# A change to a kernel

A Trainium2 kernel in raw Bass. Each change is traced through the code before it is run; then its result is given, and at the end why.

## The inputs

From the reference program:

~~~python
kernel_name = 'mk_gnn_resnorm_d2_gnn_r8_7746ac'
_drawn_inputs = setup_inputs
def setup_inputs(seed: int=0):
    np.random.seed(seed)
    _w = jnp.asarray
    def _rec_inputs():
        import jax
        import jax.numpy as jnp
        _gk = jax.random.key(seed)
        x = -0.0002117 + 1 * jax.random.normal(jax.random.fold_in(_gk, 1), (12500, 256), jnp.float32)
        src = jax.random.randint(jax.random.fold_in(_gk, 2), (200000,), 0, 12500, jnp.int32)
        dst = jax.random.randint(jax.random.fold_in(_gk, 3), (200000,), 0, 12500, jnp.int32)
        _o = jnp.argsort(dst, stable=True)
        src = src[_o]
        dst = dst[_o]
        return (x, src, dst)
    x, src, dst = _rec_inputs()
    def _L0_gnn_setup():
        import jax, jax.numpy as jnp
        import numpy as np
        N, D_DIM, K, R = (12500, 256, 4, 16)
        E_RAND = 200000
        ETA, LAM, C = (0.5, 0.1, 0.5)
        key = jax.random.key(seed)
        k1, k2, k3, k4 = jax.random.split(key, 4)
        Z = jax.random.normal(k1, (N, D_DIM), jnp.float32)
        U = jax.random.normal(k2, (K, D_DIM, R), jnp.float32) / np.float32(np.sqrt(D_DIM))
        Dmat = jax.random.normal(k3, (D_DIM, D_DIM), jnp.float32) / np.float32(np.sqrt(D_DIM))
        head_w = jnp.ones((K,), jnp.float32) / K
        rnd = jax.random.randint(k4, (2, E_RAND), 0, N)
        loops = jnp.stack([jnp.arange(N), jnp.arange(N)])
        edge_index = jnp.concatenate([rnd, loops], axis=1)
        return {'Z': Z, 'U': U, 'Dmat': Dmat, 'head_w': head_w, 'edge_index': edge_index}
    _L0_gnn_all = _L0_gnn_setup()
    _L0_gnn_in = {k: v for k, v in _L0_gnn_all.items() if k in ('U', 'Dmat', 'head_w')}
    del _L0_gnn_all
    def _L1_gnn_setup():
        import jax, jax.numpy as jnp
        import numpy as np
        N, IN_CH, HEADS, OUT_CH, E = (6250, 256, 4, 64, 100000)
        key = jax.random.key(seed)
        k1, k2, k3, k4, k5 = jax.random.split(key, 5)
        x = jax.random.normal(k1, (N, IN_CH), dtype=jnp.float32)
        edge_index = jax.random.randint(k2, (2, E), 0, N, dtype=jnp.int64)
        bw = float(np.sqrt(6.0 / (IN_CH + HEADS * OUT_CH)))
        ba = float(np.sqrt(6.0 / (HEADS + OUT_CH)))
        weight = jax.random.uniform(k3, (IN_CH, HEADS * OUT_CH), jnp.float32, -bw, bw)
        attn_l = jax.random.uniform(k4, (HEADS, OUT_CH), jnp.float32, -ba, ba)
        attn_r = jax.random.uniform(k5, (HEADS, OUT_CH), jnp.float32, -ba, ba)
        return {'x': x, 'edge_index': edge_index, 'weight': weight, 'attn_l': attn_l, 'attn_r': attn_r}
    _L1_gnn_all = _L1_gnn_setup()
    _L1_gnn_in = {k: v for k, v in _L1_gnn_all.items() if k in ('weight', 'attn_l', 'attn_r')}
    del _L1_gnn_all
    return {'x': x, 'src': src, 'dst': dst, 'L0_gnn_U': _L0_gnn_in['U'], 'L0_gnn_Dmat': _L0_gnn_in['Dmat'], 'L0_gnn_head_w': _L0_gnn_in['head_w'], 'L1_gnn_weight': _L1_gnn_in['weight'], 'L1_gnn_attn_l': _L1_gnn_in['attn_l'], 'L1_gnn_attn_r': _L1_gnn_in['attn_r']}
def setup_inputs(seed=0):
    import zlib
    import numpy as np
    out = dict(_drawn_inputs(seed))
    spreads = {'L0_gnn_head_w': (0.25, 0.6)}
    factors = {'L0_gnn_U': 2.913}
    for name, (base, spread) in spreads.items():
        noise = np.random.default_rng([zlib.crc32(name.encode()), seed]).standard_normal(out[name].shape)
        drawn = base * np.exp(spread * noise) if base else spread * noise
        out[name] = jnp.asarray(drawn.astype(out[name].dtype))
    for name, factor in factors.items():
        out[name] = (out[name] * factor).astype(out[name].dtype)
    return out
~~~

## The kernel

This version passes the check below. Parts that the changes do not touch are left out, as marked.

~~~python
from contextlib import ExitStack
import numpy as np
import concourse.bass as bass
from concourse import mybir
from concourse.alu_op_type import AluOpType as ALU
F32 = mybir.dt.float32
I32 = mybir.dt.int32
BF16 = mybir.dt.bfloat16
ACT = mybir.ActivationFunctionType
AX_X = mybir.AxisListType.X
P = 128
N = 12500
E = 200000
D = 256
DC = D // P
K, R = 4, 16
KR = K * R
H, O = 4, 64
HO = H * O
NT = -(-N // P)
ET = -(-E // P)
LASTN = N - (NT - 1) * P
B = 32
S = -(-(ET + NT) // P) * P
SG = S // P
NB = S // B
G = 8
NG = B // G
Q = 4
NSPARE = 4
ZP = 3
AW = KR + K
XW = HO + H
WW = XW + H
NEG = -1e30
PAD = P * (NT + 2)
ETA, LAM, EPS = 0.5, 0.1, 1e-5
T7 = 7
NG7 = NT // T7
HALVES = ((0, 4), (4, T7))
YT = 2
NY = NT // YT
ADDED_BY_PE = (0, 2, 4, 6)
YB = 4
XB = 6
L1_GROUPS = tuple((n, min(n + 7, NT - 7)) for n in range(0, NT - 7, 7)) + ((NT - 7, NT - 3), (NT - 3, NT))
NL1 = len(L1_GROUPS)
SCAN_PARTS = tuple((c, min(c + 6, AW)) for c in range(0, AW, 6))
assert NT % YT == 0 and NY == NB - 3 and G == 2 * Q
assert NG7 // 2 == 7 and NT % (2 * T7) == 0 and S % (2 * B) == 0 and ET + NT <= S and E % P in (0, 64)
def spread(ap, axis, n):
    shape = list(ap.shape)
    shape[axis] = n
    return ap.broadcast_to(shape)
class Count:
    def __init__(self):
        self.base, self.n, self.i, self.per = 0, 0, None, 0
    def loop(self, i, per):
        self.base, self.n, self.i, self.per = self.base + self.n, 0, i, per
    def end(self, trips):
        assert self.n == self.per, (self.n, self.per)
        self.base, self.n, self.i, self.per = self.base + self.per * trips, 0, None, 0
    def next(self):
        self.n += 1
        return self.base + self.n + (self.i * self.per if self.i is not None else 0)
def program(nc, x, src, dst, u, dmat, head_w, weight, attn_l, attn_r, out):
    ctx = ExitStack()
    with ctx:
        def sb(name, shape, dt=F32):
            return ctx.enter_context(nc.sbuf_tensor(name, shape, dt))
        def sem(name):
            return ctx.enter_context(nc.semaphore(name))
        dst_rows = nc.dram_tensor("dst_rows", (S, P), I32).ap()
        src_rows = nc.dram_tensor("src_rows", (S, P), I32).ap()
        reset_rows = nc.dram_tensor("reset_rows", (S, P), F32).ap()
        z_table = nc.dram_tensor("z_table", (NT * P, KR), F32).ap()
        xmz_table = nc.dram_tensor("xmz_table", (NT * P, D), F32).ap()
        x1_table = nc.dram_tensor("x1_table", (NT * P, D), F32).ap()
        arena = sb("arena", [P, NT * D])
        at = [0]
        def part(width):
            a = arena[:, at[0]:at[0] + width]
            at[0] += width
            assert at[0] <= NT * D
            return a
# ... lines 86 to 94 left out
        sums = part(AW * (B + 1)).rearrange("p (c j) -> p c j", c=AW)
# ... lines 96 to 106 left out
        acc = sb("acc", [P, NT + 1 + NSPARE, AW])
# ... lines 108 to 119 left out
        arow = tspace[32:33, :]
# ... lines 121 to 157 left out
        keepf = xin_flat[:, 0:AW * (B + 1)].rearrange("p (c j) -> p c j", c=AW)
        xat = [AW * (B + 1)]
        def xpart(width):
            a = xin_flat[:, xat[0]:xat[0] + width]
            xat[0] += width
            assert xat[0] <= 2 * T7 * D
            return a
        prod = xpart(G * KR).rearrange("p (j c) -> p j c", j=G)
        fwd0, fwd, rev0, rev, xexp, eexp = [xpart(P) for _ in range(6)]
        xTb_flat = xTb[:, :, :, :].rearrange("p h t d -> p (h t d)")
        state = xTb_flat[:, 0:AW * (B + 1)].rearrange("p (c j) -> p c j", c=AW)
        yat = AW * (B + 1)
        resets = xTb_flat[:, yat:yat + 2 * (P + 1)].rearrange("p (h e) -> p h e", h=2)
        yat += 2 * (P + 1)
        logits = xTb_flat[:, yat:yat + 2 * P].rearrange("p (h q) -> p h q", h=2)
        dspace = sb("dspace", [P, 2, YT, D])
        dm, gs = dspace[:, 0], dspace[:, 1]
        gT = dspace[:, :, :, :].rearrange("p h t d -> p h (t d)")
        ur = sb("ur", [P, DC, K, R])
        wur = sb("wur", [P, DC, K, R])
        wx = sb("wx", [P, DC, WW])
        attn = sb("attn", [1, 2 * HO])
# ... lines 180 to 197 left out
        psum = [ctx.enter_context(nc.psum_tensor(f"bank{i}", [P, 512], F32)) for i in range(8)]
# ... lines 199 to 210 left out
        v_step = sem("v_step")
# ... lines 212 to 225 left out
        heads_ready, heads_row = sem("heads_ready"), sem("heads_row")
        back_ready, back_col = sem("back_ready"), sem("back_col")
        x_ready, e_ready, ratio_ready, et_ready = sem("x_ready"), sem("e_ready"), sem("ratio_ready"), sem("et_ready")
        z_parts, scale_ready = sem("z_parts"), sem("scale_ready")
        weighted, hi_ready, rest_ready, mid_ready, parts_ready = (
            sem("weighted"), sem("hi_ready"), sem("rest_ready"), sem("mid_ready"), sem("parts_ready"))
        sums_ps, sums_copied, keep_ready, scan_done, state_stored = (
            sem("sums_ps"), sem("sums_copied"), sem("keep_ready"), sem("scan_done"), sem("state_stored"))
        keeprow_ready = sem("keeprow_ready")
        resets_in = [sem(f"resets_in{h}") for h in range(2)]
        xe_in, x_last_in, xe_ps, xe_copied = sem("xe_in"), sem("x_last_in"), sem("xe_ps"), sem("xe_copied")
        xmz_ps, xmz_copied, xmz_out = sem("xmz_ps"), sem("xmz_copied"), sem("xmz_out")
        xmz_in = [sem(f"xmz_in{i}") for i in range(XB)]
        x2_in = [sem(f"x2_in{i}") for i in range(NG7)]
        rec_ready, agn_ready, aT_ps, aT_ready, y_ps, y_summed, y_added = (
            sem("rec_ready"), sem("agn_ready"), sem("aT_ps"), sem("aT_ready"), sem("y_ps"), sem("y_summed"), sem("y_added"))
        var_ready, rstd_ready, nb_ready, x1_ready = sem("var_ready"), sem("rstd_ready"), sem("nb_ready"), sem("x1_ready")
        table_out = sem("table_out")
        rows_in = [[sem(f"rows_in{h}{t}") for t in range(T7)] for h in range(2)]
# ... lines 245 to 247 left out
            sem("var2_ready"), sem("rstd2_ready"), sem("nb2_ready"), sem("out_ready"))
        out_sent = [sem(f"out_sent{i}") for i in range(2)]
        FULL = E // P
        HALF = E - FULL * P
        G12 = (SG - 1) * P
        def rows_of(table, t, n):
            return table[bass.ds(t * P, n * P), :].rearrange("(t p) c -> p t c", p=P)
        def summed_by_dve(n):
            return sum(t % T7 not in ADDED_BY_PE for t in range(n + 1))
        block = ctx.enter_context(nc.Block())
        @block.sync
        def _(sp):
            sp.wait_ge(pads_set, 1)
            for e, tile in ((dst, dst_sb), (src, src_sb)):
                sp.dma_start(tile[:, 0:SG - 1, :], e[0:G12 * P].rearrange("(g p e) -> p g e", p=P, e=P)).then_inc(edges_in, 16)
                sp.dma_start(tile[0:FULL - G12, SG - 1, :], e[G12 * P:FULL * P].rearrange("(p e) -> p e", e=P)).then_inc(edges_in, 16)
                sp.dma_start(tile[FULL - G12:FULL - G12 + 1, SG - 1, 0:HALF], e[FULL * P:E].rearrange("(p e) -> p e", p=1)).then_inc(edges_in, 16)
            for c in range(DC):
                sp.dma_start(ur[:, c, :, :], u[:, c * P:(c + 1) * P, :].rearrange("k p r -> p k r")).then_inc(u_in, 16)
            def load_x(buf, g, signal):
                if type(g) is int and g == NG7 - 1:
                    sp.dma_start(xin[:, buf, 0:T7 - 1, :], rows_of(x, g * T7, T7 - 1)).then_inc(signal[buf], 16)
                    sp.dma_start(xin[0:LASTN, buf, T7 - 1, :], x[N - LASTN:N, :]).then_inc(signal[buf], 16)
                else:
                    sp.dma_start(xin[:, buf, :, :], rows_of(x, g * T7, T7)).then_inc(signal[buf], 16)
# ... lines 273 to 282 left out
            def next_x(g, h):
                sp.wait_ge(xt_ps, T7 * (g + 1))
                load_x(h, g + 2, x_in)
            def z_to_table(g):
                sp.wait_ge(zf_copied, 2 * (g + 1))
                sp.dma_start(rows_of(z_table, g * T7, T7), zf[:, bass.ds(g * T7, T7), :]).then_inc(z_out, 16)
            next_x(0, 0)
            next_x(1, 1)
# ... lines 291 to 303 left out
            def load_resets(b, h):
                sp.dma_start(resets[:, h, 0:P], spread(reset_rows[bass.ds(b * B, B), :].rearrange("j (a e) -> j a e", a=1), 1, K)
                             ).then_inc(resets_in[h], 16)
# ... lines 307 to 309 left out
            def load_tiles(n):
                if type(n) is int and n == NY - 1:
                    sp.dma_start(dspace[0:LASTN, 0, YT - 1, :], x[N - LASTN:N, :]).then_inc(x_last_in, 16)
                    sp.wait_ge(x_last_in, 16)
                    sp.dma_start(dspace[:, 0, 0:YT - 1, :], rows_of(x, n * YT, YT - 1)).then_inc(xe_in, 16)
                else:
                    sp.dma_start(dspace[:, 0, :, :], rows_of(x, n * YT, YT)).then_inc(xe_in, 16)
            def turn(b, h, store, load):
                sp.wait_ge(x_ready, b - 1)
                load_resets(b, h)
                if store:
                    sp.wait_ge(xmz_copied, b - 1)
                    sp.dma_start(rows_of(xmz_table, (b - 2) * YT, YT), xmz.rearrange("p (t d) -> p t d", t=YT)).then_inc(xmz_out, 16)
                if load:
                    load_tiles(b - 1)
# ... lines 325 to 331 left out
            def load_rows(g):
                if g == NG7 - 1:
                    sp.dma_start(x1[:, g * T7:NT - 1, :], rows_of(x, g * T7, T7 - 1)).then_inc(x2_in[g], 16)
                    sp.dma_start(x1[0:LASTN, NT - 1, :], x[N - LASTN:N, :]).then_inc(x2_in[g], 16)
                else:
                    sp.dma_start(x1[:, g * T7:(g + 1) * T7, :], rows_of(x, g * T7, T7)).then_inc(x2_in[g], 16)
            def load_xmz(g):
                sp.dma_start(xmz_buf[g % XB], rows_of(xmz_table, g * T7, T7)).then_inc(xmz_in[g % XB], 16)
            sp.wait_ge(zd_ready, NG * NB)
            sp.wait_ge(logits_ready, NB)
            for g in range(5):
                load_rows(g)
            sp.wait_ge(xmz_out, 16 * NY)
            sp.wait_ge(sums_ps, (B // Q) * NB)
            for g in range(2):
                load_xmz(g)
            sp.wait_ge(parts_ready, NG * NB)
            for g in range(5, 8):
                load_rows(g)
            sp.wait_ge(scan_done, NB)
            for g in range(2, 4):
                load_xmz(g)
            for g in range(8, NG7):
                load_rows(g)
            sp.wait_ge(state_stored, S)
            for g in range(4, XB):
                load_xmz(g)
            for g in range(NG7):
                if g + XB < NG7:
                    sp.wait_ge(y_added, (g + 1) * T7)
                    load_xmz(g + XB)
                sp.wait_ge(x1_ready, (g + 1) * T7)
                sp.dma_start(rows_of(x1_table, g * T7, T7), x1[:, g * T7:(g + 1) * T7, :]).then_inc(table_out, 16)
            for g, (n0, n1) in enumerate(L1_GROUPS):
# ... lines 366 to 374 left out
        def _(pool):
            nc.gpsimd.iota(iota_i[:, :], [[1, P]], base=0, channel_multiplier=0).then_inc(iotas, 1)
            nc.gpsimd.iota(stepno_i[:, :], [[P, SG]], base=0, channel_multiplier=1).then_inc(iotas, 1)
            pool.wait_ge(iotas, 2)
            nc.gpsimd.iota(arow, [[0, S // NSPARE], [1, NSPARE]], base=NT + 1, channel_multiplier=0).then_inc(iotas, 1)
            pool.wait_ge(walk_ready, 1)
            pool.wait_ge(rows_out, 32)
            for table, tile in ((dst_rows, dst_step), (src_rows, src_step)):
                for g in range(SG):
                    pool.indirect_dma_start(tile[:, g, :], None, table,
                                            bass.IndirectOffsetOnAxis(ap=istep_i[:, g:g + 1], axis=0)).then_inc(tiles_gathered, 16)
            pool.wait_ge(z_out, 16 * NG7)
            def gather_block(h, free):
                for g in range(NG):
                    if free is not None:
                        pool.wait_ge(parts_ready, free + g + 1)
                        nc.gpsimd.nop(nofuse=True)
                    for j in range(g * G, (g + 1) * G):
                        pool.indirect_dma_start(zs[:, h, j, 0:KR], None, z_table,
                                                bass.IndirectOffsetOnAxis(ap=sidx[:, h, j:j + 1], axis=0)).then_inc(gathered[h][g], 16)
            for b in range(2):
                pool.wait_ge(idx_ready, b + 1)
                gather_block(b, None)
            with nc.gpsimd.Fori(1, NB // 2) as i:
                for h in range(2):
                    pool.wait_ge(idx_ready, 2 * i + h + 1)
                    nc.gpsimd.nop(nofuse=True)
                    gather_block(h, (2 * i + h - 2) * NG)
            b = NB - 2
            pool.wait_ge(scan_done, b + 1)
            pool.wait_ge(state_stored, B * b)
            for g in range(NG):
                _, tiles = nc.values_load_multi_w_load_instructions(
                    arow[0:1, b * B + g * G:b * B + (g + 1) * G], engines=[mybir.EngineType.Pool], min_val=0, max_val=NT + NSPARE,
                    skip_runtime_bounds_check_because="the vector engine has clamped the node tile")
                for u in range(g * G, (g + 1) * G):
                    if u >= NSPARE:
                        pool.wait_ge(state_stored, B * b + u - NSPARE + 1)
                    nc.gpsimd.tensor_copy(acc[:, bass.ds(tiles[u % G], 1), :].rearrange("p a c -> p (a c)"), state[:, :, 1 + u]
                                          ).then_inc(state_stored, 1)
            for g in range(NG7):
                pool.wait_ge(rec_ready, 1 if g < 2 else 2)
                a = acc[:, g * T7:(g + 1) * T7, 0:KR].rearrange("p t (k r) -> p t k r", r=R)
                nc.gpsimd.tensor_tensor(a, a, spread(rec[:, g * T7:(g + 1) * T7, :].rearrange("p t (k a) -> p t k a", a=1), 3, R),
                                        ALU.mult).then_inc(agn_ready, 1)
            pool.wait_ge(table_out, 16 * NG7)
            for n in range(NT):
                h, t = n // T7 % 2, n % T7
                if n >= 2 * T7:
                    pool.wait_ge(gT_ps, n - 2 * T7 + 1)
                pool.indirect_dma_start(xin[:, h, t, :], None, x1_table,
                                        bass.IndirectOffsetOnAxis(ap=src1[:, n:n + 1], axis=0)).then_inc(rows_in[h][t], 16)
                pool.indirect_dma_start(xTb[:, h, t, :], None, x1_table,
                                        bass.IndirectOffsetOnAxis(ap=dst1[:, n:n + 1], axis=0)).then_inc(rows_in[h][t], 16)
        @block.vector
        def _(dve):
            vn = Count()
            PERIOD_STEPS = 3 + 9 + 3
            V = nc.vector
# ... lines 434 to 587 left out
            for s in range(2):
                for half in range(2):
                    ts = slice(half * NT // 2, (half + 1) * NT // 2)
                    dve.wait_ge(z_parts, 2 * s + half + 1)
                    to = zf[:, ts, :] if s == 0 else z3[:, ts, ZP - 1, :]
                    V.tensor_tensor(to, zf[:, ts, :], z3[:, ts, s, :], ALU.subtract).then_inc(z_rest, 1)
            def copy_indices(b, h):
                V.tensor_copy(didx[:, h, :], dslot[:, bass.ds(b * B, B)]).then_inc(v_step, 1)
                dve.wait_ge(v_step, vn.next())
            def make_onehot(b, h, g, reused):
                if reused and g == 0:
                    dve.wait_ge(sums_ps, (b - 1) * (B // Q))
                for j in range(g * G, (g + 1) * G):
                    last = V.tensor_scalar(onehot[:, h, j, :], iota_b[:, :], didx[:, h, j:j + 1], None, ALU.is_equal)
                last.then_inc(onehot_ready, 1)
            def head_products(b, h, g, uses):
                dve.wait_ge(zd_ready, NG * b + g + 1)
                dve.wait_ge(gathered[h][g], 16 * G * uses)
                V.tensor_tensor(prod[:, :, :], zs[:, h, g * G:(g + 1) * G, 0:KR],
                                zd_ps[g % 2][:, :].rearrange("p (j c) -> p j c", j=G), ALU.mult).then_inc(zd_used, 1)
                dve.wait_ge(zd_used, NG * b + g + 1)
                last = V.tensor_reduce(logits[:, h, g * G * K:(g + 1) * G * K], prod[:, :, :].rearrange("p j (k r) -> p (j k) r", r=R),
                                       AX_X, ALU.add)
                if g == NG - 1:
                    last.then_inc(logits_ready, 1)
                else:
                    last.then_inc(v_step, 1)
                    dve.wait_ge(v_step, vn.next())
            def copy_next_indices(b, h):
                V.tensor_copy(sidx[:, h, :], sslot[:, bass.ds(b * B, B)]).then_inc(idx_ready, 1)
            def by_head(row, k):
                return row.rearrange("a (j k) -> a j k", k=K)[:, :, k]
            def scan_steps(b, first, last=False):
                dve.wait_ge(keep_ready, b + 1)
                for c0, c1, r in ((0, KR, R), (KR, AW, 1)):
                    k1 = keepf[:, c0:c1, 1].rearrange("p (k r) -> p k r", r=r)
                    f = fac[:, :].rearrange("p (k a) -> p k a", a=1)
                    scaled = V.scalar_tensor_tensor(k1, spread(f, 2, r) if r > 1 else f, 1.0, k1, ALU.add, ALU.mult)
                scaled.then_inc(v_step, 1)
                dve.wait_ge(v_step, vn.next())
                dve.wait_ge(sums_copied, (b + 1) * (B // Q))
                if not first:
                    dve.wait_ge(state_stored, B * b)
                for c0, c1 in SCAN_PARTS:
                    part_done = V.tensor_tensor_scan(state[:, c0:c1, :].rearrange("p c j -> p (c j)"), keepf[:, c0:c1, :].rearrange("p c j -> p (c j)"),
                                                     sums[:, c0:c1, :].rearrange("p c j -> p (c j)"), 0.0, ALU.mult, ALU.add)
                part_done.then_inc(scan_done, 1)
                if not last:
                    dve.wait_ge(scan_done, b + 1)
                    V.tensor_copy(sums[:, :, 0], state[:, :, B]).then_inc(v_step, 1)
                    dve.wait_ge(v_step, vn.next())
            def period(b, h, uses, reused=True, more_idx=True, more=True):
                first = type(b) is int and b == 0
                rs = resets[:, h, :]
                rs_rev = rs[:, P:0:-1]
                def next_onehot(g):
                    if more:
                        make_onehot(b + 1, 1 - h, g, reused)
                for g in range(NG):
                    if not more and g == NG - 1:
                        scan_steps(b - 1, False)
                    head_products(b, h, g, uses)
                if more_idx:
                    copy_next_indices(b + 2, h)
                dve.wait_ge(resets_in[h], 16 * uses)
                V.tensor_reduce(inmin[:, :], rs[:, 1:P], AX_X, ALU.min)
                dve.wait_ge(lt_ready, b + 1)
                V.tensor_tensor_scan(fwd0, rs[:, 0:P], mid_ps[:, 0:P], NEG, ALU.add, ALU.max).then_inc(ends_ready, 1)
                if more:
                    copy_indices(b + 1, 1 - h)
# ... lines 658 to 662 left out
                V.tensor_tensor(rmin[0:1, :], rows[0:1, 1, :], rows[0:1, 2, :], ALU.min)
                V.tensor_tensor(rnext[0:1, 0:P - K], rows[0:1, 1, 0:P - K], rows[0:1, 2, K:P], ALU.add).then_inc(v_step, 1)
                dve.wait_ge(v_step, vn.next())
                for k in range(K):
# ... lines 667 to 672 left out
                dve.wait_ge(v_step, vn.next())
                V.tensor_tensor_scan(fwd, rs[:, 0:P], mid_ps[:, 0:P], ccol[:, :], ALU.add, ALU.max).then_inc(v_step, 1)
                dve.wait_ge(v_step, vn.next())
                V.tensor_tensor_scan(rev0[:, ::-1], rs_rev, fwd[:, ::-1], NEG, ALU.add, ALU.max).then_inc(heads_ready, 1)
                next_onehot(2)
                dve.wait_ge(heads_row, b + 1)
# ... lines 679 to 690 left out
                dve.wait_ge(v_step, vn.next())
                V.tensor_tensor_scan(rev[:, ::-1], rs_rev, fwd[:, ::-1], dcol[:, :], ALU.add, ALU.max).then_inc(v_step, 1)
                dve.wait_ge(v_step, vn.next())
                V.tensor_tensor(xexp, mid_ps[:, 0:P], rev, ALU.subtract).then_inc(x_ready, 1)
                if not first and more:
                    scan_steps(b - 1, type(b) is int and b == 1)
                dve.wait_ge(et_ready, b + 1)
                V.tensor_copy(zs[:, h, :, KR:AW], mid_ps[:, 0:P].rearrange("p (j k) -> p j k", k=K)).then_inc(weights_read, 1)
                dve.wait_ge(weights_read, b + 1)
                for g in range(NG):
                    z = zs[:, h, g * G:(g + 1) * G, 0:KR].rearrange("p j (k r) -> p j k r", r=R)
                    w = spread(zs[:, h, g * G:(g + 1) * G, KR:AW].rearrange("p j (k a) -> p j k a", a=1), 3, R)
                    V.tensor_tensor(z, z, w, ALU.mult).then_inc(weighted, 1)
                dve.wait_ge(scale_ready, b + 1)
                V.tensor_scalar(fac[:, :], row_ps[:, 386:386 + K], 1.0, first_col[:, h:h + 1], ALU.subtract, ALU.mult).then_inc(v_step, 1)
                dve.wait_ge(v_step, vn.next())
                for s, rounded, left in ((0, hi_ready, rest_ready), (1, mid_ready, parts_ready)):
                    for g in range(NG):
                        js = slice(g * G, (g + 1) * G)
                        dve.wait_ge(rounded, NG * b + g + 1)
                        V.tensor_tensor(zs[:, h, js, :] if s == 0 else wparts[:, js, ZP - 1, :], zs[:, h, js, :], wparts[:, js, s, :],
                                        ALU.subtract).then_inc(left, 1)
# ... lines 713 to 715 left out
            period(0, 0, 1, reused=False)
            period(1, 1, 1)
            with nc.vector.Fori(1, NB // 2 - 1) as i:
                vn.loop(i - 1, 2 * PERIOD_STEPS)
                for h in range(2):
                    period(2 * i + h, h, i + 1)
                vn.end(NB // 2 - 2)
            period(NB - 2, 0, NB // 2, more_idx=False)
            period(NB - 1, 1, NB // 2, more_idx=False, more=False)
            scan_steps(NB - 1, False, last=True)
            dve.wait_ge(state_stored, S)
            dve.wait_ge(xmz_out, 16 * NY)
            for t0, t1 in ((0, 2 * T7), (2 * T7, NT)):
                V.tensor_scalar(rec[:, t0:t1, :], acc[:, t0:t1, KR:AW], 1e-16, None, ALU.add).then_inc(v_step, 1)
                dve.wait_ge(v_step, vn.next())
                V.reciprocal(rec[:, t0:t1, :], rec[:, t0:t1, :]).then_inc(rec_ready, 1)
            def inverse_variance(h, m, ready):
                V.tensor_scalar(rstd[:, h, 0:m, 2], mv[:, h, 0:m, 1], EPS, None, ALU.add).then_inc(v_step, 1)
                dve.wait_ge(v_step, vn.next())
                V.reciprocal(rstd[:, h, 0:m, 2], rstd[:, h, 0:m, 2]).then_inc(ready, 1)
            def norm_bias(h, m, g, rooted, ready):
                dve.wait_ge(rooted, g + 1)
                V.scalar_tensor_tensor(rstd[:, h, 0:m, 1], mv[:, h, 0:m, 0], -1.0, rstd[:, h, 0:m, 0], ALU.mult, ALU.mult).then_inc(ready, 1)
            def row(n):
                return x1[:, n, :]
            def add_rows(n):
                g, t = n // T7, n % T7
                summed = psum[2 + n % YB][:, 0:D] if t in ADDED_BY_PE else xmz_buf[g % XB][:, t, :]
                return V.scalar_tensor_tensor(row(n), summed, 0.0, row(n), ALU.max, ALU.add)
            added = 0
            for k in range(NT + 6):
                if k < NT:
# ... lines 748 to 752 left out
                    if t not in ADDED_BY_PE:
                        b = xmz_buf[g % XB][:, t, :]
                        V.tensor_tensor(b, psum[2 + k % YB][:, 0:D], b, ALU.add).then_inc(y_summed, 1)
                if 1 <= k <= NT:
                    n = k - 1
# ... lines 758 to 830 left out
        def _(pe):
            T = nc.tensor
            def steps_of(b, g):
                _, tiles = nc.values_load_multi_w_load_instructions(
                    trow[0:1, bass.ds(b * B + g * G, G)], engines=[mybir.EngineType.PE], min_val=0, max_val=NT,
                    skip_runtime_bounds_check_because="the vector engine has clamped the node tile")
                return tiles
# ... lines 838 to 842 left out
            def transpose_x(h, t, r):
                for c in range(DC):
                    last = T.transpose(psum[r][:, c * P:(c + 1) * P], xin[:, h, t, c * P:(c + 1) * P], ident[:, :])
                last.then_inc(xt_ps, 1)
            def project_half(g, h, q):
                t0, t1 = HALVES[q]
                if not (type(g) is int and g == 0):
                    pe.wait_ge(zf_copied, 2 * g + q - 1)
                pe.wait_ge(xt_copied, T7 * g + t1)
                for c in range(DC):
                    last = T.matmul(psum[2 + q][0:KR, 0:(t1 - t0) * P], ur[:, c, :, :].rearrange("p k r -> p (k r)"),
                                    xTb[:, h, t0:t1, c * P:(c + 1) * P], start=(c == 0), stop=(c == DC - 1))
                last.then_inc(zT_ps, 1)
            def turn_half(g, q):
                t0, t1 = HALVES[q]
                pe.wait_ge(zT_copied, 2 * g + q + 1)
                T.nop(nofuse=True)
                for t in range(t0, t1):
                    last = T.transpose(psum[2 + q][:, (t - t0) * KR:(t - t0 + 1) * KR], zT[:, t * P:(t + 1) * P], ident[0:KR, 0:KR])
                last.then_inc(zf_ps, 1)
# ... lines 863 to 900 left out
            def transpose_table(n, table):
                pe.wait_ge(tab_read, n + 1)
                for g in range(SG):
                    last = T.transpose(psum[4 + g // 4][:, (g % 4) * P:(g % 4 + 1) * P], table[:, g, :], ident[:, :])
                last.then_inc(tab_ps, 1)
            def fold_and_slots():
                pe.wait_ge(prep_read, 5)
                for c in range(DC):
                    last = T.matmul(psum[4][0:KR, 0:D], wur[:, c, :, :].rearrange("p k r -> p (k r)"), mz[:, c, :], start=(c == 0), stop=(c == DC - 1))
                last.then_inc(prep_ps, 1)
                pe.wait_ge(prep_read, 6)
                pe.wait_ge(dloc_ready, 2)
                T.matmul(psum[7][:, 0:SG], shift[:, :], lastcol[:, 1:SG + 1], start=True, stop=False)
                T.matmul(psum[7][:, 0:SG], corner[:, :], lastcol[:, 0:SG], start=False, stop=True).then_inc(plast_ready, 1)
                transpose_table(0, dloc)
            project(4, False, False)
            def tiles_by_step():
                pe.wait_ge(tab_read, 3)
                for g in range(SG):
                    last = T.matmul(psum[4 + g // 4][0:1, (g % 4) * P:(g % 4 + 1) * P], tstep[:, g:g + 1], ident[:, :], start=True, stop=True)
                last.then_inc(tab_ps, 1)
# ... lines 922 to 934 left out
            def transpose_onehots(b, h, g):
                if g >= 2 or not (type(b) is int and b == 0):
                    pe.wait_ge(oneT_ready, NG * b + g - 1)
                pe.wait_ge(onehot_ready, NG * b + g + 1)
                for u in range(G):
                    last = T.transpose(tr_ps[g % 2][:, u * P:(u + 1) * P], onehot[:, h, g * G + u, :], ident_b[:, :])
                last.then_inc(oneT_ps, 1)
            def expand(b, g):
                tiles = steps_of(b, g)
                if g >= 2 or not (type(b) is int and b == 0):
                    pe.wait_ge(zd_used, NG * b + g - 1)
                pe.wait_ge(oneT_ready, NG * b + g + 1)
                for u in range(G):
                    for s in range(ZP):
                        last = T.matmul(zd_ps[g % 2][:, u * KR:(u + 1) * KR], onehotT[:, g * G + u, :],
                                        z3[:, bass.ds(tiles[u], 1), s, :].rearrange("p a c -> p (a c)"), start=(s == 0), stop=(s == ZP - 1))
                last.then_inc(zd_ready, 1)
# ... lines 952 to 962 left out
            def period(b, h, more=True, dense=True):
                def next_transposes(g):
                    if more:
                        transpose_onehots(b + 1, 1 - h, g)
                def multiply_x(t):
                    for c in range(DC):
                        last = T.matmul(zd_ps[1][:, t * D:(t + 1) * D], dspace[:, 1, t, c * P:(c + 1) * P], mz[:, c, :],
                                        start=(c == 0), stop=(c == DC - 1))
                    if t == YT - 1:
                        last.then_inc(xmz_ps, 1)
                pe.wait_ge(logits_ready, b + 1)
                T.transpose(mid_ps[:, 0:P], logits[:, h, :], ident[:, :]).then_inc(lt_ready, 1)
                pe.wait_ge(ends_ready, b + 1)
                T.matmul(row_ps[0:1, 0:P], fwd0[:, P - 1:P], ident[:, :], start=True, stop=True)
                T.matmul(row_ps[0:1, P:2 * P], inmin[:, :], ident[:, :], start=True, stop=True)
                T.matmul(row_ps[0:1, 2 * P:3 * P], resets[:, h, 0:1], ident[:, :], start=True, stop=True).then_inc(ends_row, 1)
                next_transposes(0)
                if dense:
                    pe.wait_ge(xe_in, 16 * b)
                    T.nop(nofuse=True)
                    for t in range(YT):
                        for c in range(DC):
                            last = T.transpose(zd_ps[0][:, t * D + c * P:t * D + (c + 1) * P], dspace[:, 0, t, c * P:(c + 1) * P], ident[:, :])
                    last.then_inc(xe_ps, 1)
                pe.wait_ge(carry_ready, b + 1)
                T.matmul(row_ps[:, 384:385], carry[0:1, 0:P], ones[0:1, 0:1], start=True, stop=True).then_inc(carry_col, 1)
                next_transposes(1)
                pe.wait_ge(heads_ready, b + 1)
                T.matmul(row_ps[0:1, 0:P], rev0[:, 0:1], ident[:, :], start=True, stop=True).then_inc(heads_row, 1)
                next_transposes(2)
                pe.wait_ge(back_ready, b + 1)
                T.matmul(row_ps[:, 385:386], backx[0:1, :], ones[0:1, 0:1], start=True, stop=True).then_inc(back_col, 1)
                next_transposes(3)
                if dense:
                    pe.wait_ge(xe_copied, b)
                    multiply_x(0)
                pe.wait_ge(e_ready, b + 1)
                T.transpose(mid_ps[:, 0:P], eexp, ident[:, :]).then_inc(et_ready, 1)
                pe.wait_ge(ratio_ready, b + 1)
                T.matmul(row_ps[:, 386:386 + K], ones[0:1, :], ratio[0:1, 1, :], start=True, stop=True).then_inc(scale_ready, 1)
                if dense:
                    multiply_x(1)
                if more:
                    expand(b + 1, 0)
                    if dense:
                        pe.wait_ge(xmz_copied, b)
                    expand(b + 1, 1)
                add_up(b, h, 0, 2)
                if more:
                    expand(b + 1, 2)
                add_up(b, h, 2, 4)
                if more:
                    expand(b + 1, 3)
                add_up(b, h, 4, 8)
# ... lines 1017 to 1028 left out
            def transpose_sums(g):
                pe.wait_ge(agn_ready, g + 1)
                if g >= 1:
                    pe.wait_ge(aT_ready, 2 * g)
                T.nop(nofuse=True)
                for t in range(T7):
                    last = T.transpose(psum[t // 4][0:KR, (t % 4) * P:(t % 4 + 1) * P], acc[:, g * T7 + t, 0:KR], ident[:, :])
                    if t in (3, T7 - 1):
                        last.then_inc(aT_ps, 1)
# ... lines 1038 to 1057 left out
            def transpose_rows(n):
                h, t = n // T7 % 2, n % T7
                pe.wait_ge(rows_in[h][t], 32 * (n // (2 * T7) + 1))
                if n >= 2:
                    pe.wait_ge(gT_ready, n - 1)
                for a, rows_of_tile in enumerate((xin, xTb)):
                    for c in range(DC):
                        last = T.transpose(psum[n % 2][:, (a * DC + c) * P:(a * DC + c + 1) * P], rows_of_tile[:, h, t, c * P:(c + 1) * P], ident[:, :])
                last.then_inc(gT_ps, 1)
            def project_rows(n):
                if n >= YB:
                    pe.wait_ge(xt1_copied, n - YB + 1)
                pe.wait_ge(gT_ready, n + 1)
                to = psum[2 + n % YB]
                for c in range(DC):
                    T.matmul(to[:, 0:XW], gT[:, n % 2, (DC + c) * P:(DC + c + 1) * P], wx[:, c, 0:XW], start=(c == 0), stop=False)
                for c in range(DC):
                    last = T.matmul(to[:, HO:XW], gT[:, n % 2, c * P:(c + 1) * P], wx[:, c, XW:WW], start=False, stop=(c == DC - 1))
                last.then_inc(xt1_ps, 1)
# ... lines 1077 to 1082 left out
        def _(act):
            A = nc.scalar
            def copy_zT(g, q):
                t0, t1 = HALVES[q]
                act.wait_ge(zT_ps, 2 * g + q + 1)
                if not (type(g) is int and g == 0):
                    act.wait_ge(zf_ps, 2 * g + q - 1)
                A.activation(zT[:, t0 * P:t1 * P], psum[2 + q][0:KR, 0:(t1 - t0) * P], ACT.Copy).then_inc(zT_copied, 1)
            def copy_z(g, q):
                t0, t1 = HALVES[q]
                act.wait_ge(zf_ps, 2 * g + q + 1)
                A.activation(zf[:, bass.ds(g * T7 + t0, t1 - t0), :].rearrange("p t c -> p (t c)"), psum[2 + q][:, 0:(t1 - t0) * KR],
                             ACT.Copy).then_inc(zf_copied, 1)
# ... lines 1096 to 1128 left out
            def store_states(b, g):
                _, tiles = nc.values_load_multi_w_load_instructions(
                    arow[0:1, bass.ds(b * B + g * G, G)], engines=[mybir.EngineType.Activation], min_val=0, max_val=NT + NSPARE,
                    skip_runtime_bounds_check_because="the vector engine has clamped the node tile")
                if g == 0:
                    act.wait_ge(scan_done, b + 1)
                    if not (type(b) is int and b == 0):
                        act.wait_ge(state_stored, B * b)
                for u in range(g * G, (g + 1) * G):
                    if u >= NSPARE:
                        act.wait_ge(state_stored, B * b + u - NSPARE + 1)
                    A.activation(acc[:, bass.ds(tiles[u % G], 1), :].rearrange("p a c -> p (a c)"), state[:, :, 1 + u], ACT.Copy
                                 ).then_inc(state_stored, 1)
            def copy_onehots(b, h, g):
                if not (type(b) is int and b == 0):
                    act.wait_ge(zd_ready, NG * (b - 1) + g + 1)
                act.wait_ge(oneT_ps, NG * b + g + 1)
                if g == 0:
                    A.activation(first_col[:, h:h + 1], tr_ps[0][:, 0:1], ACT.Copy)
                A.activation(onehotT[:, g * G:(g + 1) * G, :].rearrange("p j e -> p (j e)"), tr_ps[g % 2][:, :], ACT.Copy).then_inc(oneT_ready, 1)
            def copy_keeps(b):
                A.activation(keepf[:, :, 1:B + 1], spread(keep[:, bass.ds(b * B, B)].rearrange("p (a j) -> p a j", a=1), 1, AW),
                             ACT.Copy).then_inc(keep_ready, 1)
# ... lines 1152 to 1163 left out
            def period(b, h, more=True, dense=True):
                first = type(b) is int and b == 0
                states = not (type(b) is int and b < 2)
                if more:
                    copy_onehots(b + 1, 1 - h, 0)
                if dense:
                    act.wait_ge(xe_ps, b)
                    A.activation(dspace[:, 1, :, :].rearrange("p t d -> p (t d)"), zd_ps[0][:, :], ACT.Copy).then_inc(xe_copied, 1)
                if states:
                    store_states(b - 2, 2)
                if more:
                    copy_onehots(b + 1, 1 - h, 1)
                if states:
                    store_states(b - 2, 3)
                if more:
                    copy_onehots(b + 1, 1 - h, 2)
                act.wait_ge(x_ready, b + 1)
                A.activation(eexp, xexp, ACT.Exp, scale=float(R) ** -0.5).then_inc(e_ready, 1)
                A.activation(ratio[0:1, 1, :], ratio[0:1, 0, :], ACT.Exp, scale=float(R) ** -0.5).then_inc(ratio_ready, 1)
                if more:
                    copy_onehots(b + 1, 1 - h, 3)
                if dense:
                    act.wait_ge(xmz_ps, b)
                    if not (type(b) is int and b == 1):
                        act.wait_ge(xmz_out, 16 * (b - 1))
                    A.activation(xmz, zd_ps[1][:, :], ACT.Copy, bias=-ETA * LAM).then_inc(xmz_copied, 1)
                if not first:
                    act.wait_ge(sums_ps, (B // Q) * b)
                for s, made, rounded in ((0, weighted, hi_ready), (1, rest_ready, mid_ready)):
                    for g in range(NG):
                        js = slice(g * G, (g + 1) * G)
                        act.wait_ge(made, NG * b + g + 1)
                        A.activation(wparts[:, js, s, :], zs[:, h, js, :], ACT.Copy).then_inc(rounded, 1)
                copy_sums(b, first, not more)
                if not first and more:
                    store_states(b - 1, 0)
                    store_states(b - 1, 1)
            act.wait_ge(tab_read, 8)
            for g in range(NG):
                copy_onehots(0, 0, g)
            period(0, 0, dense=False)
            period(1, 1)
            with nc.scalar.Fori(1, NB // 2 - 1) as i:
                for h in range(2):
                    period(2 * i + h, h)
            period(NB - 2, 0, dense=False)
            period(NB - 1, 1, more=False, dense=False)
            for g in range(NG):
                store_states(NB - 1, g)
            def root(g, h, m, variance, ready):
                act.wait_ge(variance, g + 1)
                A.activation(rstd[:, h, 0:m, 0], rstd[:, h, 0:m, 2], ACT.Sqrt).then_inc(ready, 1)
            def copy_sums_T(g):
                if g >= 2:
                    act.wait_ge(y_ps, (g - 1) * T7)
                for q in range(2):
                    act.wait_ge(aT_ps, 2 * g + q + 1)
                    n = 4 if q == 0 else T7 - 4
                    A.activation(aT[g % 2][:, q * 4 * P:(q * 4 + n) * P], psum[q][0:KR, 0:n * P], ACT.Copy).then_inc(aT_ready, 1)
            def norm_row(n, h, t):
                return A.activation(x1[:, n, :], x1[:, n, :], ACT.Identity, bias=rstd[:, h, t, 1:2], scale=rstd[:, h, t, 0:1])
# ... lines 1225 to 1233 left out
            def copy_rows_T(n):
                act.wait_ge(gT_ps, n + 1)
                if n >= 2:
                    act.wait_ge(xt1_ps, n - 1)
                A.activation(gT[:, n % 2, :], psum[n % 2][:, :], ACT.Copy).then_inc(gT_ready, 1)
            def copy_xt(n, g, n0):
                act.wait_ge(xt1_ps, n + 1)
                if n == n0 and g >= 2:
                    act.wait_ge(xt_used, g - 1)
                A.activation(xto[:, g % 2, n - n0, 0:XW], psum[2 + n % YB][:, 0:XW], ACT.Copy).then_inc(xt1_copied, 1)
            def exp_logits(g, n0, n1):
                act.wait_ge(lg_ready, g + 1)
                z = lg[:, g % 2, 0:n1 - n0, :]
                A.activation(z, z, ACT.Exp).then_inc(lg_exp, 1)
            def finish_group(g, n0, n1):
                root(g, g % 2, n1 - n0, var2_ready, rstd2_ready)
                act.wait_ge(nb2_ready, g + 1)
                for n in range(n0, n1):
                    last = norm_row(n, g % 2, n - n0)
                last.then_inc(out_ready, 1)
# ... lines 1254 to 1265 left out
_INS = ["x", "src", "dst", "L0_gnn_U", "L0_gnn_Dmat", "L0_gnn_head_w", "L1_gnn_weight", "L1_gnn_attn_l", "L1_gnn_attn_r"]
def kernel(**inputs):
# ... lines 1268 to 1271 left out
    for name in _INS:
        a = np.ascontiguousarray(inputs[name])
        arrays[f"in_{name}"] = a
        args.append(nc.dram_tensor(f"in_{name}", a.shape, mybir.dt.from_np(a.dtype), kind="ExternalInput").ap())
    out = nc.dram_tensor("out_0", (N, D), F32, kind="ExternalOutput").ap()
# ... lines 1277 to 1280 left out
~~~

## The check

Each version is built for the chip and then run in the instruction-level simulator with its race detector on. The run must end, and the outputs must be finite and agree with the reference within bounds. A version can fail by a data race, a semaphore race, a deadlock, NaN or inf, wrong values, a read of memory that it has not written, or a refusal by the build. The simulator fills memory that was never written with NaN and refuses most reads of bytes that still belong to an earlier tile.

## Change 1, to the kernel above

~~~diff
--- before.py
+++ after.py
@@ -167,6 +167,7 @@
         xTb_flat = xTb[:, :, :, :].rearrange("p h t d -> p (h t d)")
         state = xTb_flat[:, 0:AW * (B + 1)].rearrange("p (c j) -> p c j", c=AW)
         yat = AW * (B + 1)
+        state_a = arena[:, 4 * T7 * D:4 * T7 * D + AW * (B + 1)].rearrange("p (c j) -> p c j", c=AW)
         resets = xTb_flat[:, yat:yat + 2 * (P + 1)].rearrange("p (h e) -> p h e", h=2)
         yat += 2 * (P + 1)
         logits = xTb_flat[:, yat:yat + 2 * P].rearrange("p (h q) -> p h q", h=2)
@@ -232,6 +233,7 @@
         sums_ps, sums_copied, keep_ready, scan_done, state_stored = (
             sem("sums_ps"), sem("sums_copied"), sem("keep_ready"), sem("scan_done"), sem("state_stored"))
         keeprow_ready = sem("keeprow_ready")
+        last_stored = [sem(f"last_stored{i}") for i in range(2)]
         resets_in = [sem(f"resets_in{h}") for h in range(2)]
         xe_in, x_last_in, xe_ps, xe_copied = sem("xe_in"), sem("x_last_in"), sem("xe_ps"), sem("xe_copied")
         xmz_ps, xmz_copied, xmz_out = sem("xmz_ps"), sem("xmz_copied"), sem("xmz_out")
@@ -254,6 +256,8 @@
             return table[bass.ds(t * P, n * P), :].rearrange("(t p) c -> p t c", p=P)
         def summed_by_dve(n):
             return sum(t % T7 not in ADDED_BY_PE for t in range(n + 1))
+        def by_pool(u):
+            return u % NSPARE == NSPARE - 1
         block = ctx.enter_context(nc.Block())
         @block.sync
         def _(sp):
@@ -339,7 +343,7 @@
                 sp.dma_start(xmz_buf[g % XB], rows_of(xmz_table, g * T7, T7)).then_inc(xmz_in[g % XB], 16)
             sp.wait_ge(zd_ready, NG * NB)
             sp.wait_ge(logits_ready, NB)
-            for g in range(5):
+            for g in range(4):
                 load_rows(g)
             sp.wait_ge(xmz_out, 16 * NY)
             sp.wait_ge(sums_ps, (B // Q) * NB)
@@ -351,9 +355,11 @@
             sp.wait_ge(scan_done, NB)
             for g in range(2, 4):
                 load_xmz(g)
-            for g in range(8, NG7):
+            sp.wait_ge(state_stored, B * (NB - 1))
+            for g in (4, *range(8, NG7)):
                 load_rows(g)
-            sp.wait_ge(state_stored, S)
+            sp.wait_ge(last_stored[0], B - B // NSPARE)
+            sp.wait_ge(last_stored[1], B // NSPARE)
             for g in range(4, XB):
                 load_xmz(g)
             for g in range(NG7):
@@ -410,8 +416,22 @@
                 for u in range(g * G, (g + 1) * G):
                     if u >= NSPARE:
                         pool.wait_ge(state_stored, B * b + u - NSPARE + 1)
-                    nc.gpsimd.tensor_copy(acc[:, bass.ds(tiles[u % G], 1), :].rearrange("p a c -> p (a c)"), state[:, :, 1 + u]
+                    nc.gpsimd.tensor_copy(acc[:, bass.ds(tiles[u % G], 1), :].rearrange("p a c -> p (a c)"), state_a[:, :, 1 + u]
                                           ).then_inc(state_stored, 1)
+            b = NB - 1
+            for g in range(NG):
+                _, tiles = nc.values_load_multi_w_load_instructions(
+                    arow[0:1, b * B + g * G:b * B + (g + 1) * G], engines=[mybir.EngineType.Pool], min_val=0, max_val=NT + NSPARE,
+                    skip_runtime_bounds_check_because="the vector engine has clamped the node tile")
+                if g == 0:
+                    pool.wait_ge(scan_done, b + 1)
+                    pool.wait_ge(state_stored, B * b)
+                for u in range(g * G, (g + 1) * G):
+                    if by_pool(u):
+                        if u >= NSPARE:
+                            pool.wait_ge(last_stored[1], u // NSPARE)
+                        nc.gpsimd.tensor_copy(acc[:, bass.ds(tiles[u % G], 1), :].rearrange("p a c -> p (a c)"), state[:, :, 1 + u]
+                                              ).then_inc(last_stored[1], 1)
             for g in range(NG7):
                 pool.wait_ge(rec_ready, 1 if g < 2 else 2)
                 a = acc[:, g * T7:(g + 1) * T7, 0:KR].rearrange("p t (k r) -> p t k r", r=R)
@@ -617,7 +637,7 @@
                 V.tensor_copy(sidx[:, h, :], sslot[:, bass.ds(b * B, B)]).then_inc(idx_ready, 1)
             def by_head(row, k):
                 return row.rearrange("a (j k) -> a j k", k=K)[:, :, k]
-            def scan_steps(b, first, last=False):
+            def begin_scan(b):
                 dve.wait_ge(keep_ready, b + 1)
                 for c0, c1, r in ((0, KR, R), (KR, AW, 1)):
                     k1 = keepf[:, c0:c1, 1].rearrange("p (k r) -> p k r", r=r)
@@ -626,16 +646,21 @@
                 scaled.then_inc(v_step, 1)
                 dve.wait_ge(v_step, vn.next())
                 dve.wait_ge(sums_copied, (b + 1) * (B // Q))
+            def scan_parts(to, parts):
+                for c0, c1 in parts:
+                    part_done = V.tensor_tensor_scan(to[:, c0:c1, :].rearrange("p c j -> p (c j)"), keepf[:, c0:c1, :].rearrange("p c j -> p (c j)"),
+                                                     sums[:, c0:c1, :].rearrange("p c j -> p (c j)"), 0.0, ALU.mult, ALU.add)
+                return part_done
+            def end_scan(b, frm):
+                dve.wait_ge(scan_done, b + 1)
+                V.tensor_copy(sums[:, :, 0], frm[:, :, B]).then_inc(v_step, 1)
+                dve.wait_ge(v_step, vn.next())
+            def scan_steps(b, first):
+                begin_scan(b)
                 if not first:
                     dve.wait_ge(state_stored, B * b)
-                for c0, c1 in SCAN_PARTS:
-                    part_done = V.tensor_tensor_scan(state[:, c0:c1, :].rearrange("p c j -> p (c j)"), keepf[:, c0:c1, :].rearrange("p c j -> p (c j)"),
-                                                     sums[:, c0:c1, :].rearrange("p c j -> p (c j)"), 0.0, ALU.mult, ALU.add)
-                part_done.then_inc(scan_done, 1)
-                if not last:
-                    dve.wait_ge(scan_done, b + 1)
-                    V.tensor_copy(sums[:, :, 0], state[:, :, B]).then_inc(v_step, 1)
-                    dve.wait_ge(v_step, vn.next())
+                scan_parts(state, SCAN_PARTS).then_inc(scan_done, 1)
+                end_scan(b, state)
             def period(b, h, uses, reused=True, more_idx=True, more=True):
                 first = type(b) is int and b == 0
                 rs = resets[:, h, :]
@@ -643,9 +668,15 @@
                 def next_onehot(g):
                     if more:
                         make_onehot(b + 1, 1 - h, g, reused)
+                        return
+                    if g == 0:
+                        begin_scan(b - 1)
+                    n = len(SCAN_PARTS) // NG
+                    part_done = scan_parts(state_a, SCAN_PARTS[g * n:(g + 1) * n])
+                    if g == NG - 1:
+                        part_done.then_inc(scan_done, 1)
+                        end_scan(b - 1, state_a)
                 for g in range(NG):
-                    if not more and g == NG - 1:
-                        scan_steps(b - 1, False)
                     head_products(b, h, g, uses)
                 if more_idx:
                     copy_next_indices(b + 2, h)
@@ -722,8 +753,11 @@
                 vn.end(NB // 2 - 2)
             period(NB - 2, 0, NB // 2, more_idx=False)
             period(NB - 1, 1, NB // 2, more_idx=False, more=False)
-            scan_steps(NB - 1, False, last=True)
-            dve.wait_ge(state_stored, S)
+            begin_scan(NB - 1)
+            dve.wait_ge(state_stored, B * (NB - 2))
+            scan_parts(state, SCAN_PARTS).then_inc(scan_done, 1)
+            dve.wait_ge(last_stored[0], B - B // NSPARE)
+            dve.wait_ge(last_stored[1], B // NSPARE)
             dve.wait_ge(xmz_out, 16 * NY)
             for t0, t1 in ((0, 2 * T7), (2 * T7, NT)):
                 V.tensor_scalar(rec[:, t0:t1, :], acc[:, t0:t1, KR:AW], 1e-16, None, ALU.add).then_inc(v_step, 1)
@@ -1208,8 +1242,21 @@
                     period(2 * i + h, h)
             period(NB - 2, 0, dense=False)
             period(NB - 1, 1, more=False, dense=False)
+            b, n = NB - 1, 0
             for g in range(NG):
-                store_states(NB - 1, g)
+                _, tiles = nc.values_load_multi_w_load_instructions(
+                    arow[0:1, b * B + g * G:b * B + (g + 1) * G], engines=[mybir.EngineType.Activation], min_val=0, max_val=NT + NSPARE,
+                    skip_runtime_bounds_check_because="the vector engine has clamped the node tile")
+                if g == 0:
+                    act.wait_ge(scan_done, b + 1)
+                    act.wait_ge(state_stored, B * b)
+                for u in range(g * G, (g + 1) * G):
+                    if not by_pool(u):
+                        if n >= NSPARE - 1:
+                            act.wait_ge(last_stored[0], n - NSPARE + 2)
+                        A.activation(acc[:, bass.ds(tiles[u % G], 1), :].rearrange("p a c -> p (a c)"), state[:, :, 1 + u], ACT.Copy
+                                     ).then_inc(last_stored[0], 1)
+                        n += 1
             def root(g, h, m, variance, ready):
                 act.wait_ge(variance, g + 1)
                 A.activation(rstd[:, h, 0:m, 0], rstd[:, h, 0:m, 2], ACT.Sqrt).then_inc(ready, 1)
~~~

### Trace

1. The hunks, in the diff's order.
 - `state_a`: a new view of `arena`, floats 4·T7·D on, AW·(B+1) long.
 - `last_stored[0..1]`: two new semaphores.
 - `by_pool(u)`: true for u % 4 == 3.
 - SP: the first `load_rows` loop shrinks to groups 0..3. Group 4 moves behind `state_stored >= B*(NB-1)`, with groups 8 on. The wait on `state_stored >= S` becomes two waits on `last_stored`.
 - Pool: the block NB-2 copies read `state_a`. A new loop stores every fourth step of block NB-1 from `state`.
 - DVE: `scan_steps` is split into `begin_scan`, `scan_parts` and `end_scan`. In the last period `next_onehot(g)` scans three parts into `state_a`.
 - DVE tail: the scan of NB-1 waits for `state_stored >= B*(NB-2)`, then for `last_stored`.
 - ACT: the last block stores only steps that are not Pool's.

2. Constants. N = 12500 gives NT = 98. E = 200000 gives ET = 1563. ET+NT = 1661 rounds to S = 1664, so SG = 13 and NB = 52. NG = 4, AW = 68, B+1 = 33, T7 = 7, D = 256, NG7 = 14. `SCAN_PARTS` steps by 6 over 68: 12 parts, the last (66, 68). `n = 12 // 4 = 3`, so g = 0..3 covers parts 0..11 with none lost.

3. Do the state counts still meet? ACT stores blocks 0..49 on `state_stored`: 50·32 = 1600. Pool waits for `state_stored >= B*b` with b = 50, 1600, then adds 32 for 1632 = B·51. ACT's last block waits for 1632, and so does Pool's new loop. SP waits for B·(NB-1) = 1632. All are reachable, and Pool's increments start only after ACT's 1600, so no value can be met by a mix. This closes on `pool.wait_ge(state_stored, B * b)`.

4. `last_stored`. ACT stores 24 steps: u = 0,1,2,4,5,6 and so on. At n = 3 (u = 4) it waits for `last_stored[0] >= 1`, so spare 0 is free again; at n = 23 it waits for 21. Pool stores u = 3,7,..,31: at u = 7 it waits for 1, at u = 31 for 7. The final waits are B - B//NSPARE = 24 and 8. Each semaphore has one incrementing engine. The spare rows of `arow`'s iota repeat with period 4, so Pool keeps the fourth spare and ACT the other three. How pad steps are mapped is left out, so that is not judged.

5. Does the last period deadlock? In period 51 `next_onehot(0)` calls `begin_scan(50)`, which waits for keep_ready 51 and sums_copied 51·8 = 408. Block 50's sums are copied by ACT at the end of its period 50 (`copy_sums` is left out), and that period asks DVE for nothing from period 51 in the printed lines. The calls `next_onehot(0)` and (1) sit partly in left-out lines; (2) is printed after `heads_ready`. PE waits for `carry_ready` and `back_ready`, which DVE reaches only after some of the scan parts. No printed wait closes a cycle. `scan_done` reaches 51 at g = 3 and 52 in the tail, in order.

6. `v_step` counts. `begin_scan` makes one increment and one `next()`, `end_scan` one of each. The old `scan_steps` made two, or one when last. The totals in the looped periods stay unchanged, so the `PERIOD_STEPS` assertion is unaffected.

7. `fac`: does the scan of block 50 read the right factor? `begin_scan(50)` runs before period 51's `V.tensor_scalar(fac[:, :], ...)`, so it reads the value left by period 50. It closes there.

8. `state` for the final scan: DVE waits for `state_stored >= B * (NB - 2)` = 1600, all reads of `state` for blocks 0..49. Block 50 no longer lies in `state`, so 1600 is enough. The carry comes from `state_a[:, :, B]`, through `end_scan(b - 1, state_a)`, which waits for `scan_done` first. Operands stay legal: Pool reads and writes SBUF only, as the Trainium skill requires in saying GpSimd cannot touch PSUM.

9. Where does `state_a` lie? Start: 4·7·256 = 7168. Length: 68·33 = 2244. End: 9412. `x1` is declared in left-out lines, but a tile row set of NT·D floats per partition equals the arena's whole size, and the diff takes the start 4·T7·D and moves group 4 of `load_rows`, so group g of `x1` is floats g·1792 to (g+1)·1792. Group 4 is 7168..8960. Group 5 is 8960..10752. `state_a` is thus longer than one group: 452 floats, 8960..9412, lie in group 5. In `state_a` these start at offset 1792 = 54·33 + 10, so columns c = 54 (from j = 10) to 67, which include the four attention sums 64..67.

10. Is anything still live under `state_a` when DVE writes it? What the arena holds there is left out. Groups 0..4 were loadable after zd_ready = 208 and logits_ready = 52. `head_products` of block 51 waits for `zd_ready` up to 208 before any scan part, which fits group 4's range. Floats 8960..9412 were gated by `parts_ready`, a later point, but their owner is not visible, so no finding rests here.

11. When is group 5 loaded? SP runs
 `sp.wait_ge(parts_ready, NG * NB)`
 `for g in range(5, 8): load_rows(g)`
 and this loop is untouched. The waits before it are zd_ready 208, logits_ready 52, xmz_out, sums_ps 416 and parts_ready 208. The wait on `state_stored >= B*(NB-1)` comes only afterwards, before `for g in (4, *range(8, NG7))`.

12. Who still reads floats 8960..9412 then? Pool's block 50 loop: `nc.gpsimd.tensor_copy(acc[...], state_a[:, :, 1 + u])`, for u = 0..31, all 68 columns. For u = 0, columns c ≥ 55 fall in group 5; for u = 31 (j = 32), c ≥ 54 do. Pool starts after scan_done 51 and state_stored 1600.

13. Does any earlier SP wait imply that Pool is done? `parts_ready` 208 comes from DVE at the end of period 51, after `weighted`, `hi_ready`, `rest_ready` and `mid_ready`, which go between DVE and ACT. ACT in period 51 stores block 49 and waits for `state_stored` values up to 1600 only. PE in period 51 waits for ACT and DVE signals in the printed lines; `add_up` and `copy_sums` are partly left out, but the sums of block 51 need the scan of block 50, not its stores. Pool's last increments, 1601..1632, are awaited by ACT's last block (1632), by Pool itself and by SP after the load. So nothing printed orders Pool's reads before the DMA of group 5. In the other direction the DMA follows DVE's writes, through `parts_ready`.

14. DMA and Pool run on separate engines; the Trainium skill says engines are independent and unsynchronised accesses to one memory are a real hazard. The load writes 128 partitions across 8960..10752 while Pool may still be copying. On a schedule where Pool is late, `acc` columns 54..67 would take `x` values; the race detector needs only the missing order.

15. Group 4 itself is sound: it waits for 1632. Groups 8 on are later too. `load_xmz(2..3)` keeps its gate, and `load_xmz(4..5)` waits for 24 and 8.

16. Weighing. Counts, spares, carry and progress close. The fault met first is the unordered pair of step 13: the group 5 DMA write against Pool's reads of the tail of `state_a`. It rests on `x1` spanning the arena from float 0, which the size and the moved group both indicate. A data race is forecast.

Verdict before the run: it fails with a data race (chance of passing: 9 in 100).

### Result

The version failed with a data race.

~~~text
RaceCondition: Single-core race (core 0)
WRITE(arena) without proper synchronization with prior op READ(arena) which is Pool instruction #1730, but this WRITE is only synchronized with Pool instructions through #8. The current op is SDMA packets on HWDGE queue of SP (qSPDynamicHW) engines 0,1,2,3,4,5,6,7,8,9,10,11,12,13,14,15 (#202 on engine 0).
Prior Instruction I-1207 :  PL TensorCopy out=[dt.float32@acc_set:R[Pool_tmp_1212][[7004, 128], [1, 68]]] in=[dt.float32@arena_set+7200:[[25088, 128], [33, 68]]]  update:S[state_stored]++1
Current Instruction I-265 :  SP DMACopy wait:S[parts_ready]>=208 out=[dt.float32@arena_set+8960:[[25088, 128], [256, 7], [1, 256]]] in=[dt.float32@in_x_set+1146880:[[256, 128], [32768, 7], [1, 256]]] queue=qSPDynamicHW mode=Copy oob_is_err=True cce_op=AluOpType.bypass single_packet=False ant_dge_precooked=True  update:S[x2_in5]+=16
~~~

## Trying a fix

Steps 9 to 13 found it: SP's group 5 write at +8960, after only parts_ready 208, is unordered with Pool's u = 31 read from +7200. Placing `state_a` in groups 3 and 4, both loaded after 1632, also avoids floats 8960..9412, whose owner is unseen.

~~~diff
--- before.py
+++ after.py
@@ -168,5 +168,5 @@
         state = xTb_flat[:, 0:AW * (B + 1)].rearrange("p (c j) -> p c j", c=AW)
         yat = AW * (B + 1)
-        state_a = arena[:, 4 * T7 * D:4 * T7 * D + AW * (B + 1)].rearrange("p (c j) -> p c j", c=AW)
+        state_a = arena[:, 3 * T7 * D:3 * T7 * D + AW * (B + 1)].rearrange("p (c j) -> p c j", c=AW)
         resets = xTb_flat[:, yat:yat + 2 * (P + 1)].rearrange("p (h e) -> p h e", h=2)
         yat += 2 * (P + 1)
@@ -344,5 +344,5 @@
             sp.wait_ge(zd_ready, NG * NB)
             sp.wait_ge(logits_ready, NB)
-            for g in range(4):
+            for g in range(3):
                 load_rows(g)
             sp.wait_ge(xmz_out, 16 * NY)
@@ -357,5 +357,5 @@
                 load_xmz(g)
             sp.wait_ge(state_stored, B * (NB - 1))
-            for g in (4, *range(8, NG7)):
+            for g in (3, 4, *range(8, NG7)):
                 load_rows(g)
             sp.wait_ge(last_stored[0], B - B // NSPARE)
~~~

The view now spans floats 5376..7620, inside groups 3 and 4, which the passing kernel could load after zd_ready 208 and logits_ready 52. DVE has both before its first scan part, and SP loads both groups only after state_stored 1632. Every group is still loaded once on its own x2_in semaphore, so the counts stay. The remaining risk is a second fault in the left-out lines around next_onehot(0) and next_onehot(1). Chance of passing: 84 in 100.

The patched version passed the check.

The pass confirms that with `state_a` at 5376..7620 the load of group 5 no longer meets Pool's copies, and that the loads of groups 3 and 4, behind 1632, do not meet them either; the patched version was not run on a chip. This cures the fault and gives up the early load of group 3, while group 5 keeps its place.

## Why change 1 failed

The Trainium skill gives the deciding rule: engines run in parallel, and only semaphores order them. Before the change, Pool's block 50 copies read `state`, which lies in `xTb`, so no early group load into `arena` could meet them. On a chip the copies could read values of `x` when Pool is late, though no chip run shows it.

The trace in hindsight. Steps 9 and 11 to 13 decided it: the overlap of 452 floats, the untouched group 5 load, and the absence of a wait on Pool.

Step 13 is loose: "`state_stored` values up to 1600 only" for ACT's period 51 stores; the largest value waited for there is 32·49 + 28 = 1596. The conclusion stands.

Step 9 placed `x1` by inference, since its declaration is left out; the write address in the message settles that for group 5. Step 10 left open who held the floats under `state_a` earlier. The patched version moves the view off 8960..9412, so its pass does not say who owned them.

Step 5 says that ACT's period 50 asks DVE for nothing from period 51, but through PE it does: `expand(51, 2)` waits for `zd_used` 205, from the first `head_products` of period 51, before PE can finish the sums of block 50. Those products run before `begin_scan(50)`, so the conclusion of no cycle stands. Step 4 left the mapping of pad steps open. No second fault was named, and none showed.

To carry over. When a buffer is moved into memory that later loads fill in groups, compute its end and compare it with every group boundary; the load of each group it reaches must be ordered after the buffer's last reader, here, with Pool reading and SP loading, by a direct wait or through a chain of waits.
